# A change to a kernel

A Trainium2 kernel in raw Bass. Each change is traced through the code before it is run; then its result is given, and at the end why.

## The inputs

From the reference program:

~~~python
kernel_name = 'mk_gnn_ffn_d4_gnn_r8_9f68f3'
~~~

The reference program's inputs, by name, type and shape:

~~~text
x: float32 [2500, 256]
src: int32 [80000]
dst: int32 [80000]
L0_gnn_W_l: float32 [256, 256]
L0_gnn_W_r: float32 [256, 256]
L0_gnn_b_r: float32 [256]
L0_ffn_Wr: float32 [256, 8]
L0_ffn_br: float32 [8]
L0_ffn_W1: float32 [8, 256, 512]
L0_ffn_b1: float32 [8, 512]
L0_ffn_W2: float32 [8, 512, 256]
L0_ffn_b2: float32 [8, 256]
L0_ffn_gamma: float32 [256]
L0_ffn_beta: float32 [256]
L1_gnn_W: float32 [256, 256]
L1_gnn_b: float32 [256]
L1_gnn_gamma: float32 [256]
L1_gnn_beta: float32 [256]
L1_ffn_router_w1: float32 [256, 128]
L1_ffn_router_b1: float32 [128]
L1_ffn_router_w2: float32 [128, 6]
L1_ffn_router_b2: float32 [6]
L1_ffn_expert_w1: float32 [6, 256, 256]
L1_ffn_expert_b1: float32 [6, 256]
L1_ffn_expert_w2: float32 [6, 256, 256]
L1_ffn_expert_b2: float32 [6, 256]
L1_ffn_expert_w3: float32 [6, 256, 256]
L1_ffn_expert_b3: float32 [6, 256]
L2_gnn_W1: float32 [256, 1024]
L2_gnn_b1: float32 [1024]
L2_gnn_W2: float32 [1024, 256]
L2_gnn_b2: float32 [256]
L2_ffn_gamma: float32 [256]
L2_ffn_beta: float32 [256]
L2_ffn_Wr: float32 [256, 8]
L2_ffn_br: float32 [8]
L2_ffn_W1: float32 [8, 256, 512]
L2_ffn_b1: float32 [8, 512]
L2_ffn_W2: float32 [8, 512, 256]
L2_ffn_b2: float32 [8, 256]
L3_gnn_W: float32 [256, 64]
L3_gnn_Wl: float32 [4, 64]
L3_gnn_Wr: float32 [4, 64]
L3_gnn_b: float32 [64]
L3_ffn_Wr: float32 [256, 8]
L3_ffn_br: float32 [8]
L3_ffn_W1: float32 [8, 256, 256]
L3_ffn_b1: float32 [8, 256]
L3_ffn_g1: float32 [8, 256]
L3_ffn_be1: float32 [8, 256]
L3_ffn_m1: float32 [8, 256]
L3_ffn_v1: float32 [8, 256]
L3_ffn_W2: float32 [8, 256, 256]
L3_ffn_b2: float32 [8, 256]
L3_ffn_g2: float32 [8, 256]
L3_ffn_be2: float32 [8, 256]
L3_ffn_m2: float32 [8, 256]
L3_ffn_v2: float32 [8, 256]
L3_ffn_Wo: float32 [8, 256, 256]
L3_ffn_bo: float32 [8, 256]
~~~

## The kernel

This version passes the check below. Parts that the changes do not touch are left out, as marked.

~~~python
from contextlib import ExitStack
import concourse.bass as bass
from concourse import mybir
F32 = mybir.dt.float32
F32R = mybir.dt.float32r
F16 = mybir.dt.float16
I32 = mybir.dt.int32
ALU = mybir.AluOpType
ACT = mybir.ActivationFunctionType
AX = mybir.AxisListType
P = 128
N = 2500
# ... lines 13 to 16 left out
BLK = 512
NB = NP // BLK
TB = BLK // P
# ... lines 20 to 50 left out
    def step(self, ins):
        ins.then_inc(self.sem, 1)
        self.n = self.n + 1
# ... lines 54 to 62 left out
def phase_setup(nc, m, x, src, dst):
# ... lines 64 to 85 left out
    ):
# ... lines 87 to 120 left out
        def _(dve):
# ... lines 122 to 161 left out
            dve.sem_inc(turned_rng, 1)
# ... lines 163 to 199 left out
def stats_steps(own, dve, st, mean, var, tmp, twice):
    own.step(dve.tensor_tensor(mean, st[:, :, 1], st[:, :, 4], ALU.add))
    own.step(dve.tensor_tensor(tmp, st[:, :, 1], st[:, :, 4], ALU.subtract))
    own.join(dve.tensor_tensor(var, st[:, :, 2], st[:, :, 5], ALU.add))
    own.step(dve.tensor_scalar(mean, mean, 0.5, None, ALU.mult))
    own.step(dve.tensor_scalar(var, var, 1.0 / D, None if twice else EPS, ALU.mult, *(() if twice else (ALU.add,))))
    own.join(dve.tensor_tensor(tmp, tmp, tmp, ALU.mult))
    own.join(dve.scalar_tensor_tensor(var, tmp, 0.25, var, ALU.mult, ALU.add))
    if twice:
        own.join(dve.tensor_scalar(var, var, 1.0 + EPS, EPS * EPS, ALU.mult, ALU.add))
RSQRT_SEED = 1597463007.0
def pool_norm(own, pool, st, mean, var, tmp, rstd, off, twice=False, scale=None):
    own.step(pool.tensor_tensor(mean, st[:, :, 1], st[:, :, 4], ALU.add))
    own.step(pool.tensor_tensor(tmp, st[:, :, 1], st[:, :, 4], ALU.subtract))
    own.join(pool.tensor_tensor(var, st[:, :, 2], st[:, :, 5], ALU.add))
    own.step(pool.tensor_scalar(mean, mean, 0.5, None, ALU.mult))
# ... lines 216 to 223 left out
    own.join(pool.tensor_copy(rstd.bitcast(I32), tmp))
    for _ in range(3):
        own.join(pool.tensor_tensor(tmp, rstd, rstd, ALU.mult))
        own.join(pool.tensor_tensor(tmp, tmp, var, ALU.mult))
        own.join(pool.tensor_scalar(tmp, tmp, -0.5, 1.5, ALU.mult, ALU.add))
        own.join(pool.tensor_tensor(rstd, rstd, tmp, ALU.mult))
    if scale is not None:
        own.join(pool.tensor_tensor(rstd, rstd, scale, ALU.mult))
    own.join(pool.tensor_tensor(tmp, mean, rstd, ALU.mult))
    own.join(pool.tensor_scalar(off, tmp, -1.0, None, ALU.mult))
def prepare(nc, m, mats, all_stored, ahead):
# ... lines 235 to 265 left out
    ):
        @block.sync
        def _(sp):
# ... lines 269 to 272 left out
            sp.sem_inc(written, 1)
# ... lines 274 to 340 left out
        def _(dve):
# ... lines 342 to 347 left out
            dve.sem_inc(root, 1)
# ... lines 349 to 406 left out
def phase_counts(nc, m, mats):
    sem = nc.alloc_semaphore
    built, slot_free = sem("onehots_built"), sem("onehots_used")
    x_own, want_root, root = sem("x_stats"), sem("x_var"), sem("x_root")
# ... lines 411 to 414 left out
    with (
        nc.sbuf_tensor("x_st", [P, NT, 6], F32) as x_st,
        nc.sbuf_tensor("x_stat", [P, 3, NT], F32) as x_stat,
# ... lines 418 to 420 left out
    ):
# ... lines 422 to 427 left out
        ):
# ... lines 429 to 439 left out
            def _(dve):
# ... lines 441 to 465 left out
                mean, var, tmp = (x_stat[:, i, :] for i in range(3))
                for t in range(NT):
                    own.step(dve.bn_stats(x_st[:, t, :], m.x[:, t, :]))
                dve.wait_ge(x_own, NT)
                stats_steps(own, dve, x_st, mean, var, tmp, False)
                dve.sem_inc(want_root, 1)
# ... lines 472 to 476 left out
            def _(pe):
                regs = [pe.alloc_register(f"strip_units{i}") for i in range(GT * QS)]
                need, at, inside = unit_registers(pe, "pe")
                pe.sem_inc(slot_free, SR)
# ... lines 481 to 528 left out
            def _(act):
                act.sem_inc(low_out, 4)
                act.sem_inc(row_out, 2)
# ... lines 532 to 539 left out
                def copy_row(t, u, b, stored):
# ... lines 541 to 543 left out
                    cut = slice(b * BLK, (b + 1) * BLK)
                    act.activation(row[:, u, :, cut], tps[:, (u + b) % 2, :, :], ACT.Copy,
# ... lines 546 to 567 left out
                act.wait_ge(want_root, 1)
# ... lines 569 to 599 left out
def phase_norm(nc, m, name, src, out, outT=None, gamma=None, beta=None, scale=None, finish=None, kept=None, twice=False,
               ahead=None):
    sem = nc.alloc_semaphore
    dve_own, want_root, root, rooted, normed, ready = (
        sem(f"{name}_{s}") for s in ("dve", "want_root", "root", "rooted", "normed", "ready"))
# ... lines 605 to 608 left out
    with (
        nc.sbuf_tensor(f"{name}_st", [P, NT, 6], F32) as st,
        nc.sbuf_tensor(f"{name}_mean", [P, NT], F32) as mean,
        nc.sbuf_tensor(f"{name}_var", [P, NT], F32) as var,
        nc.sbuf_tensor(f"{name}_tmp", [P, NT], F32) as tmp,
        nc.sbuf_tensor(f"{name}_off", [P, NT], F32) as off,
# ... lines 615 to 617 left out
    ):
# ... lines 619 to 637 left out
        def _(dve):
            own = Steps(dve, dve_own)
            for t in range(NT):
                dve.bn_stats(st[:, t, :], src[:, t, :]).then_inc(dve_own, 1)
            own.n = NT
            dve.wait_ge(dve_own, NT)
            stats_steps(own, dve, st, mean[:, :], var[:, :], tmp[:, :], twice)
            dve.tensor_copy(var[:, :], var[:, :]).then_inc(want_root, 1)
# ... lines 646 to 649 left out
            if by_act:
                dve.scalar_tensor_tensor(off[:, :], mean[:, :], -1.0, tmp[:, :], ALU.mult, ALU.mult).then_inc(rooted, 1)
            for b in range(NB):
                for t in range(b * TB, (b + 1) * TB):
                    if b not in by_act:
                        dve.tensor_scalar(out[:, t, :], src[:, t, :], mean[:, t:t + 1], tmp[:, t:t + 1],
# ... lines 656 to 672 left out
        def _(act):
            act.wait_ge(want_root, 1)
# ... lines 675 to 677 left out
            for b in by_act:
                for t in range(b * TB, (b + 1) * TB):
                    act.activation(out[:, t, :], src[:, t, :], ACT.Identity, bias=off[:, t:t + 1],
# ... lines 681 to 700 left out
def phase_gather(nc, m, name, y, kind, first, row=None, w=None, w_self=None, bias=None, gamma=None, beta=None, kept=None, ahead=None, bn=None):
# ... lines 702 to 706 left out
    with (
# ... lines 708 to 713 left out
        nc.sbuf_tensor(f"{name}_st", [P, 2, NT, 6], F32) as st,
        nc.sbuf_tensor(f"{name}_stat", [P, 2, 3, NT], F32) as stat,
        nc.sbuf_tensor(f"{name}_off", [P, NT], F32) as off,
# ... lines 717 to 724 left out
    ):
# ... lines 726 to 732 left out
        want_root, root, off_made, scaled, ready, turned, turned_out, affine_in, stored = (
            sem(f"{name}_{n}") for n in ("want_root", "root", "off_made", "scaled", "ready", "turned", "turned_out",
# ... lines 735 to 787 left out
        def _(pe):
# ... lines 789 to 797 left out
            for b in range(NB):
# ... lines 799 to 840 left out
                if kind == "mean":
# ... lines 842 to 862 left out
        def _(act):
            def take_root(b, i):
                act.wait_ge(want_root, b * ROOTS + i + 1)
                var = stat[:, i, 1, b * TB:(b + 1) * TB]
                act.activation(var, var, ACT.Sqrt).then_inc(root, 1)
            def norm_part(b):
                take_root(b, 0)
                if kind == "loop":
                    act.wait_ge(off_made, b + 1)
                    for t in range(b * TB, (b + 1) * TB):
                        act.activation(m.o[:, t, :], m.o[:, t, :], ACT.Identity, bias=off[:, t:t + 1],
                                       scale=stat[:, 0, 2, t:t + 1]).then_inc(scaled, 1)
                    take_root(b, 1)
# ... lines 876 to 887 left out
            for b in range(NB):
                act.wait_ge(lin_mm, b)
                if kind == "mean":
# ... lines 891 to 897 left out
        def _(dve):
# ... lines 899 to 905 left out
            def stats(b, i, src):
                cut = slice(b * TB, (b + 1) * TB)
                for t in range(b * TB, (b + 1) * TB):
                    own.step(dve.bn_stats(st[:, i, t, :], src[:, t, :]))
                dve.wait_ge(own.sem, own.n)
                mean, var, tmp = (stat[:, i, j, cut] for j in range(3))
                stats_steps(own, dve, st[:, i, cut, :], mean, var, tmp, False)
                dve.sem_inc(want_root, 1)
                dve.wait_ge(root, b * ROOTS + i + 1)
                own.join(dve.reciprocal(tmp, var))
                return mean, tmp
            def scale_x(b, i):
                for t in range(b * TB, (b + 1) * TB):
                    dve.tensor_scalar(x_out[:, t, :], m.x[:, t, :], stat[:, i, 0, t:t + 1], stat[:, i, 2, t:t + 1],
                                      ALU.subtract, ALU.mult).then_inc(ready, 1)
            def add_to_x(b):
                v, xv = part(m.o, b), part(m.x, b)
                mean, tmp = stats(b, 0, m.o)
                dve.scalar_tensor_tensor(off[:, b * TB:(b + 1) * TB], mean, -1.0, tmp, ALU.mult, ALU.mult).then_inc(off_made, 1)
# ... lines 925 to 930 left out
            for b in range(NB):
                if kind == "keep":
                    dve.wait_ge(agg_mm, b + 1)
                    cut = slice(b * BLK, (b + 1) * BLK)
                    dve.scalar_tensor_tensor(m.xT[:, :, cut], ps[:, :, :], AGG_SCALE,
                                             m.dinv_row[:, cut].unsqueeze(1).to_broadcast([P, DK, BLK]), ALU.mult,
                                             ALU.mult).then_inc(agg_out, 1)
                    if bn is not None and b == BN_AT:
# ... lines 939 to 941 left out
                        dve.sem_inc(bn_dve, 1)
                        for i in range(2):
                            own.join(dve.tensor_scalar(v_sb[:, i, 4, :], v_sb[:, i, 4, :], 1e-3, None, ALU.add))
                        dve.sem_inc(bn_dve, 1)
# ... lines 946 to 953 left out
                        dve.sem_inc(bn_dve, 1)
                    continue
                dve.wait_ge(lin_mm, b + 1)
                for q in range(TB):
                    t = b * TB + q
                    if kind == "mean":
# ... lines 960 to 1017 left out
def phase_routed(nc, m, name, kind, EX, wr, br, widths, mats, biases, bout, func, RB, held, wr1=None, br1=None):
# ... lines 1019 to 1028 left out
    NPT = NBK * RT
# ... lines 1030 to 1051 left out
    with ExitStack() as ctx:
        sb = lambda n, shape, dt=F32: ctx.enter_context(nc.sbuf_tensor(f"{name}_{n}", shape, dt))
# ... lines 1054 to 1059 left out
        with ExitStack() as wctx:
# ... lines 1061 to 1078 left out
            with ExitStack() as rctx:
                rb = lambda n, shape, dt=F32: rctx.enter_context(nc.sbuf_tensor(f"{name}_{n}", shape, dt))
# ... lines 1081 to 1109 left out
                put, get, off = (rb(n, [P, NPT]) for n in ("put", "get", "off"))
# ... lines 1111 to 1116 left out
                with nc.Block() as block:
# ... lines 1118 to 1232 left out
                    def _(dve):
                        own = Steps(dve, dve_own)
                        asked = [0]
                        def exp():
                            dve.sem_inc(want_exp, 1)
# ... lines 1238 to 1251 left out
                        if r.late:
                            own.join(dve.tensor_tensor(s.d, s.m2, s.m1, ALU.subtract))
                            dve.sem_inc(want_exp, 1)
# ... lines 1255 to 1283 left out
                        dve.sem_inc(hot_high, 1)
                        dve.tensor_tensor(highs[:, :, 1, :], hit[:, :, :],
                                          tile_no[:, :].unsqueeze(2).to_broadcast([P, 2 * NT, NPT]), ALU.mult)
                        for u in range(2):
                            cut = slice(u * NT, (u + 1) * NT)
                            dve.tensor_tensor(lows[:, cut, :], lo_no[:, :].unsqueeze(1).to_broadcast([P, NT, P]),
                                              flat_lo[:, cut].unsqueeze(2).to_broadcast([P, NT, P]),
# ... lines 1291 to 1299 left out
                        own.join(dve.scalar_tensor_tensor(off[:, :], put[:, :], float(P), trash[:, :], ALU.is_lt, ALU.mult))
                        own.step(dve.tensor_tensor(get[:, :], get[:, :], put[:, :], ALU.add))
                        own.join(dve.scalar_tensor_tensor(off[:, :], put[:, :], -float(P), off[:, :], ALU.add, ALU.add))
                        own.step(dve.tensor_scalar(get[:, :], get[:, :], float(P), 0.0, ALU.subtract, ALU.max))
                        own.join(dve.tensor_copy(r.put_i[:, :], off[:, :]))
                        own.join(dve.tensor_copy(r.get_i[:, :], get[:, :]))
            routed_blocks(nc, m, name, r, pair_w)
def routed_blocks(nc, m, name, r, pair_w):
# ... lines 1308 to 1332 left out
    with ExitStack() as ctx:
        sb = lambda n, shape, dt=F32: ctx.enter_context(nc.sbuf_tensor(f"{name}_{n}", shape, dt))
# ... lines 1335 to 1347 left out
        with nc.Block() as block:
# ... lines 1349 to 1391 left out
            def _(pe):
                expert = {}
                def side(i, s, b, k, cut):
                    if r.held and i == NH:
                        return r.w_parts[i][s][:, ds(expert[b], 1), k, cut].rearrange("p a n -> p (a n)")
                    return r.w_parts[i][s][:, b % 2, k, cut]
# ... lines 1398 to 1406 left out
                def layer(i, b):
# ... lines 1408 to 1410 left out
                    for f in range(FT[i]):
                        if b:
                            pe.wait_ge(h_act[i], (b - 1) * FT[i] + f + 1)
                        for k in range(KT[i]):
                            for j, (a, c) in enumerate(PARTS):
                                mm = pe.matmul(h_ps[i][:, f, 0:RB], side(i, a, b, k, slice(f * P, (f + 1) * P)),
# ... lines 1417 to 1419 left out
                def last(b):
# ... lines 1421 to 1427 left out
                    for q in range(RT):
# ... lines 1429 to 1431 left out
                        for k in range(KT[NH]):
                            for j, (a, c) in enumerate(PARTS):
                                mm = pe.matmul(y_ps[:, n % 2, q % YQ, :], h_parts[-1][c][:, b % 2, k, q * P:(q + 1) * P],
                                               side(NH, a, b, k, slice(0, D)), start=(k == 0 and j == 0),
# ... lines 1436 to 1474 left out
            def _(dve):
# ... lines 1476 to 1506 left out
                for b in range(HB):
# ... lines 1508 to 1515 left out
                    dve.sem_inc(summed[b], 1)
def phase_experts(nc, m, name, EX, func, widths, mats, biases, dest, picked=False, bn=None, loaded=0, dense=None, row=None, behind=None, closing=None):
# ... lines 1518 to 1526 left out
    y_mm, y_add = (sem(f"{name}_{s}") for s in ("y_mm", "y_add"))
# ... lines 1528 to 1536 left out
    if dense:
# ... lines 1538 to 1544 left out
        want_root, root = sem(f"{name}_want_root"), sem(f"{name}_root")
    with ExitStack() as ctx:
        sb = lambda n, shape, dt=F32: ctx.enter_context(nc.sbuf_tensor(f"{name}_{n}", shape, dt))
# ... lines 1548 to 1551 left out
        h_home = o_flat if dense else m.dinv_row if behind else xT_flat
# ... lines 1553 to 1561 left out
        if picked:
            r = Mem()
            wr_sb, br_sb = sb("wr", [P, DK, RX]), sb("br", [P, RX])
            lg, wd, mean = sb("lg", [P, 1, RX]), sb("wd", [P, 1, RX]), sb("mean", [P, DK])
# ... lines 1566 to 1582 left out
        if behind:
            gamma, beta, kept, wr, br = behind
            EX_R = wr.shape[1]
            (b_loaded, st_made, p_own, p_norm, d_own, d_norm, want_root, root, scaled, turned, turned_out, rows_ready, stored,
             lgT_made, lgT_out, back_made, turned_late) = (sem(f"{name}_{s}") for s in (
                 "b_loaded", "st_made", "p_own", "p_norm", "d_own", "d_norm", "want_root", "root", "scaled", "turned",
# ... lines 1589 to 1594 left out
            st, stat = m.wd[:, :, 0:6], m.deg_part[:, :, 0:5].rearrange("p t j -> p j t")
            lgT = m.dinv_row[0:EX_R, :]
            BY_POOL = NB - 2
# ... lines 1598 to 1601 left out
        if closing:
            c_gamma, c_scale, c_ahead = closing
            (g_in, c_ahead_in, c_own, c_pool, first_st, first_norm, sum_st, sum_norm, want_root, root, c_scaled) = (
                sem(f"{name}_{s}") for s in (
                    "g_in", "ahead_in", "c_own", "c_pool", "first_st", "first_norm", "sum_st", "sum_norm", "want_root", "root",
# ... lines 1607 to 1609 left out
            BY_POOL = NB - 2
            def c_cut(lo, hi):
                cut = slice(lo * TB, hi * TB)
                return [c_st[:, cut, :]] + [c_stat[:, i, cut] for i in range(5)]
# ... lines 1614 to 1633 left out
        def load_pair(eng, e2):
            for u in range(2):
# ... lines 1636 to 1640 left out
                if isinstance(e2, int) and not picked and u < loaded:
                    eng.sem_inc(w_in[u], 16 * NL)
                elif isinstance(e2, int) and dense and u == 0:
                    for i in range(NL):
                        eng.dma_start(w_sb[i][:, u, :, :], mats[i](e)).then_inc(w_first[i], 16)
                    eng.sem_inc(w_in[u], 16 * NL)
# ... lines 1647 to 1662 left out
        def _(sp):
# ... lines 1664 to 1669 left out
            if behind:
# ... lines 1671 to 1696 left out
        def _(pool):
# ... lines 1698 to 1700 left out
            if behind:
                own = Steps(pool, p_own)
                for b in range(BY_POOL):
                    cut = slice(b * TB, (b + 1) * TB)
                    pool.wait_ge(st_made, b + 1)
                    pool_norm(own, pool, st[:, cut, :], *(stat[:, i, cut] for i in range(5)), twice=True)
                    pool.sem_inc(p_norm, 1)
# ... lines 1708 to 1712 left out
            if closing:
                own = Steps(pool, c_pool)
                for b in range(BY_POOL + 1):
                    if b < BY_POOL:
                        pool.wait_ge(first_st, b + 1)
                        pool_norm(own, pool, *c_cut(b, b + 1))
                        pool.sem_inc(first_norm, 1)
                    if b:
                        pool.wait_ge(sum_st, b)
                        pool_norm(own, pool, *c_cut(b - 1, b), scale=c_scale[:, (b - 1) * TB:b * TB])
                        pool.sem_inc(sum_norm, 1)
# ... lines 1724 to 1728 left out
        def _(pe):
# ... lines 1730 to 1758 left out
            def last(e2, v, routing=False):
# ... lines 1760 to 1766 left out
                for q in range(TB):
# ... lines 1768 to 1774 left out
                    pe.wait_ge(y_add, n * TB + (q + 1))
# ... lines 1776 to 1819 left out
            def pair(e2, more, routing=False):
                for v in range(per_pair):
                    if NH == 2:
                        layer1(e2, v)
                    if routing and v:
                        pe.wait_ge(y_add, v * TB + TB)
# ... lines 1826 to 1853 left out
            pe.sem_inc(y_mm, YC)
            if NH == 2:
                pe.sem_inc(h_mm[1], HC)
            if dense:
                turn_x(0)
                turn_x(1)
            layer0(0, 0)
            if dense:
                logits(0)
                turn_x(2)
            if pairs > 1:
                if dense:
                    pair(0, True, True)
                with pe.Fori(1 if dense else 0, pairs - 1) as e2:
                    pair(e2, True)
            pair(pairs - 1, False)
            if behind:
                def behind_turn(b):
                    if b < BY_POOL:
                        pe.wait_ge(rows_ready, b + 1)
                    else:
                        pe.wait_ge(scaled, (b + 1) * TB)
                    if b >= 2:
                        pe.wait_ge(turned_out, (b - 1) * DK)
                    for k in range(DK):
                        for q in range(TB):
                            mm = pe.transpose(turned_at(b, k)[:, q * P:(q + 1) * P], m.o[:, b * TB + q, k * P:(k + 1) * P],
                                              m.ident[:, :])
                        mm.then_inc(turned, 1)
                def behind_logits(b):
                    if b < BY_POOL:
                        pe.wait_ge(turned_out, (b + 1) * DK)
                    else:
                        pe.wait_ge(turned_late, (b - BY_POOL + 1) * DK)
                    if b >= 2:
                        pe.wait_ge(lgT_out, b - 1)
                    for k in range(DK):
                        mm = pe.matmul(y_ps[0:EX_R, b % 2, :], wr_sb[:, k, :], m.xT[:, k, b * BLK:(b + 1) * BLK],
                                       start=(k == 0), stop=(k == DK - 1))
                    mm.then_inc(lgT_made, 1)
                def behind_back(b):
                    pe.wait_ge(lgT_out, b + 1)
                    for t in range(b * TB, (b + 1) * TB):
                        mm = pe.transpose(y_ps[:, 2, t * EX_R:(t + 1) * EX_R], lgT[:, t * P:(t + 1) * P], m.ident[0:EX_R, 0:EX_R])
                    mm.then_inc(back_made, 1)
                pe.wait_ge(h_act[0], (per_pair + 1) * FT[0])
# ... lines 1900 to 1918 stand in the diff
            for i in range(NH):
                act.sem_inc(h_act[i], FT[i])
            def hidden(i, e2, v):
                u, b = v // NB, v % NB
                n = e2 * per_pair + v
                if i == NH - 1:
                    act.wait_ge(y_mm, n * TB + (YC - TB))
                else:
                    act.wait_ge(h_mm[i + 1], n * FT[i + 1] + (HC - FT[i + 1]))
                if b == 0:
                    act.wait_ge(b_in[u], (e2 + 1) * (16 * NH))
                for f in range(FT[i]):
                    act.wait_ge(h_mm[i], n * FT[i] + (f + 1 + (HC if i else 0)))
                    bias = b_sb[i][:, u, 0, f:f + 1]
                    scale = 1.0 if bn is None else b_sb[i][:, u, 1, f:f + 1]
                    act.wait_ge(h_low[i], n * FT[i] + (f + 1))
                    w = width(b)
                    act.activation(h_sb[i][:, f, 0:w], h_ps[i][:, f, 0:w], func, bias=bias, scale=scale)
                    act.activation(h_parts[i][0][:, v % 2, f, 0:w], h_ps[i][:, f, 0:w], func, bias=bias,
                                   scale=scale).then_inc(h_act[i], 1)
            def high_weights(e2, u, layers=range(NL), first=False):
                if not first:
                    act.wait_ge(w_in[u], (e2 + 1) * (16 * NL))
                for i in layers:
                    if first:
                        act.wait_ge(w_first[i], 16)
                    act.activation(w_parts[i][0][:, u, :, :], w_sb[i][:, u, :, :], ACT.Copy).then_inc(w_high[u], 1)
            def high_x(b):
                cut = slice(b * BLK, (b + 1) * BLK)
                if dense:
                    act.wait_ge(x_turned, b + 1)
                    act.activation(x_part(0, b), turned_x(b), ACT.Copy).then_inc(x_high, 1)
                    return
                act.activation(x_parts[0][:, :, cut], m.xT[:, :, cut], ACT.Copy).then_inc(x_high, 1)
            def scale_rows(b):
                if b < BY_POOL:
                    act.wait_ge(p_norm, b + 1)
                else:
                    act.wait_ge(d_norm, b - BY_POOL + 1)
                for t in range(b * TB, (b + 1) * TB):
                    act.activation(m.o[:, t, :], m.x[:, t, :], ACT.Identity, bias=stat[:, 4, t:t + 1],
                                   scale=stat[:, 3, t:t + 1]).then_inc(scaled, 1)
            def take_root(b):
                var = stat[:, 1, b * TB:(b + 1) * TB]
                act.wait_ge(want_root, b - BY_POOL + 1)
                act.activation(var, var, ACT.Sqrt).then_inc(root, 1)
# ... lines 1965 to 1970 left out
            def closing_root(i):
                var = c_cut(*((3, 4), (4, 5), (3, 5))[i])[2]
                act.wait_ge(want_root, i + 1)
# ... lines 1974 to 1978 left out
            def behind_out(b):
                act.wait_ge(lgT_made, b + 1)
                act.activation(lgT[:, b * BLK:(b + 1) * BLK], y_ps[0:EX_R, b % 2, :], ACT.Identity, bias=br_sb).then_inc(lgT_out, 1)
# ... lines 1982 to 1990 left out
            def pair(e2, more, routing=False):
                for v in range(per_pair):
# ... lines 1993 to 2010 left out
                    if behind and 0 <= v - NB - 1 < BY_POOL:
                        scale_rows(v - NB - 1)
                    if closing and 0 <= v - NB - 2 < BY_POOL - 1:
# ... lines 2014 to 2021 left out
            if picked:
                act.activation(x_parts[0][:, 1, 0:N], m.xT[:, 1, 0:N], ACT.Copy, accum_out=mean[:, 1:2]).then_inc(x_high, 1)
                act.activation(x_parts[0][:, 0, 0:N], m.xT[:, 0, 0:N], ACT.Copy).then_inc(x_high, 1)
                for i, ap in enumerate((lg[:, :, :], lg[:, :, :], r.d)):
                    act.wait_ge(want_exp, i + 1)
                    act.activation(ap, ap, ACT.Exp).then_inc(exped, 1)
                act.wait_ge(r_pe, 2)
                act.activation(w_row[0:RX, :], y_ps[0:RX, 1, D:D + P], ACT.Copy).then_inc(w_turned, 1)
            if dense:
                high_weights(0, 0, (0,), True)
                high_x(0)
                high_x(1)
                high_weights(0, 0, range(1, NL), True)
            else:
                if not picked:
                    high_x(0)
                high_weights(0, 0)
            if dense:
                act.wait_ge(r_loaded, 32)
                act.activation(wr_parts[0][:, :, :], wr_sb[:, :, :], ACT.Copy).then_inc(wr_high, 1)
            elif not picked:
                for b in range(1, NB):
                    high_x(b)
            if not dense:
                act.wait_ge(x_low, NB)
            hidden(0, 0, 0)
            if dense:
                copy_logits(0)
                high_x(2)
                tail_root(act, m, want_root, root, NT - TB, NT)
            if pairs > 1:
                if dense:
                    pair(0, True, True)
                with act.Fori(1 if dense else 0, pairs - 1) as e2:
                    pair(e2, True)
            pair(pairs - 1, False)
            if closing:
                act.wait_ge(sum_norm, BY_POOL)
                scale_sums(range((BY_POOL - 1) * TB, BY_POOL * TB))
                closing_root(1)
                closing_root(2)
                act.wait_ge(c_scaled, 1)
                scale_sums(range(BY_POOL * TB, BY_POOL * TB + TB))
            if behind:
                act.wait_ge(b_loaded, 96)
# ... lines 2067 to 2078 stand in the diff
            if not picked:
                dve.sem_inc(y_add, TB)
            for i in range(NH):
                dve.sem_inc(h_low[i], FT[i])
            own = Steps(dve, sem(f"{name}_dve"))
            if picked:
                r_own = Steps(dve, r_dve)
                asked = [0]
                def exp():
                    dve.sem_inc(want_exp, 1)
                    asked[0] += 1
                    dve.wait_ge(exped, asked[0])
                L, no = lg[:, :, :], m.expert_no[:, 0:1, 0:RX]
                r_own.join(dve.tensor_reduce(mean[:, 0:1], m.xT[:, 0, 0:N], AX.X, ALU.add))
                dve.wait_ge(x_high, 1)
                r_own.join(dve.tensor_scalar(mean[:, :], mean[:, :], 1.0 / N, None, ALU.mult))
                dve.tensor_copy(mean_w[:, :, :], mean[:, :].unsqueeze(2).to_broadcast([P, DK, P])).then_inc(mean_in, 1)
                dve.wait_ge(r_loaded, 48)
                dve.wait_ge(r_pe, 1)
                r_own.join(dve.tensor_tensor(L, y_ps[:, 0:1, D:D + RX], br_sb[:, :].unsqueeze(1), ALU.add))
                softmax_steps(r_own, dve, exp, L, r.m1, r.tmp, 1, RX)
                capacity = float(-(-N * 5 // (4 * RX)))
                r_own.join(dve.tensor_scalar(r.rest, L, float(N), None, ALU.mult))
                r_own.join(dve.reciprocal(r.rest, r.rest))
                r_own.join(dve.tensor_scalar(r.rest, r.rest, capacity, 1.0, ALU.mult, ALU.min))
                r_own.join(dve.tensor_tensor(L, L, r.rest, ALU.mult))
                softmax_steps(r_own, dve, exp, L, r.m1, r.tmp, 1, RX)
                top2_picks(r_own, dve, L, r, no, 1, RX)
                r_own.step(dve.tensor_scalar(m.picks[0:1, 0:1], r.i1[0:1, :], 8.0, None, ALU.add))
                r_own.join(dve.tensor_scalar(m.picks[0:1, 1:2], r.i2[0:1, :], 8.0, None, ALU.add))
                dve.sem_inc(picks_made, 1)
                top2_weights(r_own, dve, exp, r)
                r_own.step(dve.tensor_tensor(r.hot1, r.hot1, r.w1.unsqueeze(2).to_broadcast([P, 1, RX]), ALU.mult))
                r_own.step(dve.tensor_copy(m.pair_w[:, 0:1], r.w1))
                r_own.step(dve.tensor_copy(m.pair_w[:, 1:2], r.w2))
                r_own.join(dve.tensor_tensor(r.hot2, r.hot2, r.w2.unsqueeze(2).to_broadcast([P, 1, RX]), ALU.mult))
                dve.tensor_tensor(wd[:, :, :], r.hot1, r.hot2, ALU.add).then_inc(w_ready, 1)
                dve.wait_ge(x_high, 2)
            def x_rest(b):
                cut = slice(b * BLK, b * BLK + (width(b) if picked else BLK))
                if not picked:
                    dve.wait_ge(x_high, b + 1)
# ... lines 2121 to 2123 left out
                dve.tensor_tensor(x_parts[1][:, :, cut], m.xT[:, :, cut], x_parts[0][:, :, cut].bitcast(F32),
# ... lines 2125 to 2133 left out
            def last_stats():
                x_own = Steps(dve, x_dve)
                for t in range(NT - TB, NT):
                    x_own.step(dve.bn_stats(m.tail_st[:, t, :], m.x[:, t, :]))
                dve.wait_ge(x_dve, x_own.n)
                tail_norm(x_own, dve, m, want_root, root, NT - TB, NT)
# ... lines 2140 to 2151 left out
            else:
                if not picked:
                    x_rest(0)
                    low_weights(dve, 0, 0, 0, first_low)
                for b in range(0 if picked else 1, NB):
                    x_rest(b)
            r_own = Steps(dve, r_dve) if dense else None
            def route(i):
                lo, hi = (TB * b for b in ROUTED[i])
                L, T, at = lg[:, lo:hi, :], hi - lo, top[:, lo:hi]
                raw = y_ps[:, BACK[i], 0:T * EX].rearrange("p (t e) -> p t e", e=EX)
                wide = lambda a: a.unsqueeze(2).to_broadcast([P, T, EX])
                dve.wait_ge(logits_made, i + 1)
                r_own.join(dve.tensor_reduce(at, raw, AX.X, ALU.max))
                r_own.join(dve.tensor_tensor(L, raw, wide(at), ALU.subtract))
                dve.sem_inc(logits_read, 1)
                dve.sem_inc(want_exp, 1)
                dve.wait_ge(exped, i + 1)
                r_own.join(dve.tensor_reduce(at, L, AX.X, ALU.add))
                r_own.join(dve.reciprocal(at, at))
                dve.tensor_tensor(m.wd[:, lo:hi, :], L, wide(at), ALU.mult).then_inc(w_ready, 1)
                dve.wait_ge(w_ready, i + 1)
            def add_biases(v):
                lo, hi = mixed_tiles(v)
                dve.wait_ge(mixed, v - MIX_AT[0] + 1)
                for at in range(lo, hi, TB):
                    d = dest[:, at:at + TB, :]
                    half = D if at == lo else 0
                    ins = dve.tensor_tensor(d, y_ps[:, :, half:half + D], d, ALU.add)
                ins.then_inc(added, 1)
                dve.wait_ge(added, v - MIX_AT[0] + 1)
            if picked:
                low_weights(dve, 0, 0, 0, first_low)
                dve.wait_ge(mixed, 1)
                for b in range(NB):
                    v = dest[:, b * TB:(b + 1) * TB, :]
                    dve.tensor_tensor(v, v, y_ps[:, 2, D:2 * D].unsqueeze(1).to_broadcast([P, TB, D]), ALU.add)
                dve.sem_inc(y_add, TB)
            def low(i, e2, v):
                n = e2 * per_pair + v
                for f in range(FT[i]):
                    dve.wait_ge(h_act[i], (n + 1) * FT[i] + (f + 1))
# ... lines 2194 to 2210 stand in the diff
            def affine_rows(b):
                v = tiles(m.o, b)
                ga, be = (gb[:, i:i + 1, :].to_broadcast([P, TB, D]) for i in range(2))
                dve.wait_ge(b_loaded, 96)
                dve.wait_ge(scaled, (b + 1) * TB)
                if b >= BY_POOL:
                    dve.wait_ge(turned, (b + 1) * DK)
                n_own.join(dve.tensor_tensor(v, v, ga, ALU.mult))
                dve.tensor_tensor(v, v, be, ALU.add).then_inc(rows_ready, 1)
            def turned_late_rows(b):
                for k in range(DK):
                    dve.wait_ge(turned, b * DK + k + 1)
                    dve.tensor_scalar(m.xT[:, k, b * BLK:(b + 1) * BLK], turned_at(b, k), gT[:, 0, k:k + 1], gT[:, 1, k:k + 1],
                                      ALU.mult, ALU.add).then_inc(turned_late, 1)
            def stat_of(i, t):
                return c_stat[:, i, t:t + 1]
            def sum_rows(t):
                n_own.join(dve.scalar_tensor_tensor(m.o[:, t, :], m.o[:, t, :], stat_of(0, t), c_gb, ALU.subtract, ALU.mult))
                n_own.step(dve.scalar_tensor_tensor(m.x[:, t, :], m.o[:, t, :], stat_of(3, t), m.x[:, t, :], ALU.mult, ALU.add))
            def sum_stats(b):
                dve.wait_ge(c_own, n_own.n)
                for t in range(b * TB, (b + 1) * TB):
                    n_own.step(dve.bn_stats(c_st[:, t, :], m.x[:, t, :]))
                dve.wait_ge(c_own, n_own.n)
                dve.sem_inc(sum_st, 1)
            def closing_steps(lo, hi):
                st, mean, var, tmp, rstd, off = c_cut(lo, hi)
                stats_steps(n_own, dve, st, mean, var, tmp, False)
                dve.sem_inc(want_root, 1)
            def closing_rstd(i, lo, hi):
                st, mean, var, tmp, rstd, off = c_cut(lo, hi)
                dve.wait_ge(root, i + 1)
                n_own.join(dve.reciprocal(rstd, var))
            def closing_tile(b, q):
                t = b * TB + q
                dve.wait_ge(y_add, (NB + b) * TB + q + 1 + TB)
                n_own.step(dve.bn_stats(c_st[:, t, :], m.o[:, t, :]))
                if b == 0 and q == 0:
                    dve.wait_ge(g_in, 16)
                    dve.wait_ge(row_added, NB)
                if b and q == 0 and b <= BY_POOL:
                    dve.wait_ge(first_norm, b)
                if b:
                    sum_rows(t - TB)
            def closing_block(b):
                dve.wait_ge(c_own, n_own.n)
                dve.sem_inc(first_st, 1)
                if b == BY_POOL:
                    closing_steps(b, b + 1)
                if 1 <= b <= BY_POOL:
                    sum_stats(b - 1)
                if b == BY_POOL:
                    closing_rstd(0, b, b + 1)
                if b > BY_POOL:
                    closing_steps(b, b + 1)
                    sum_stats(b - 1)
                    closing_rstd(1, b, b + 1)
                    for q in range(TB):
                        sum_rows(b * TB + q)
                    sum_stats(b)
                    closing_steps(b - 1, b + 1)
                    st, mean, var, tmp, rstd, off = c_cut(b - 1, b + 1)
                    closing_rstd(2, b - 1, b + 1)
                    n_own.join(dve.tensor_tensor(rstd, rstd, c_scale[:, (b - 1) * TB:(b + 1) * TB], ALU.mult))
                    dve.scalar_tensor_tensor(off, mean, -1.0, rstd, ALU.mult, ALU.mult).then_inc(c_scaled, 1)
                    for t in range(b * TB, (b + 1) * TB):
                        dve.tensor_scalar(m.xn[:, t, :], m.x[:, t, :], stat_of(0, t), stat_of(3, t), ALU.subtract, ALU.mult)
            n_own = Steps(dve, d_own) if behind else Steps(dve, c_own) if closing else None
            def pair(e2, more, routing=False):
                for v in range(per_pair):
                    u, b = v // NB, v % NB
                    n = e2 * per_pair + v
                    if routing and v in MIX_AT:
                        add_biases(v)
                    if NH == 2:
                        low(1, e2, v)
                    if routing and v == 1:
                        x_rest(3)
                        x_rest(4)
                    if v + 1 < per_pair:
                        low(0, e2, v + 1)
                    elif more:
                        low(0, e2 + 1, 0)
                    if routing and v in (0, 2):
                        route(v // 2)
                    for q in range(TB):
                        t = b * TB + q
                        dve.wait_ge(y_mm, n * TB + (q + 1 + YC))
                        tokens = min(P, width(b) - q * P)
                        if picked:
                            w = m.pair_w[0:tokens, u:u + 1]
                        elif dense:
                            w = m.wd[0:tokens, t, ds(e2 * 2 + u, 1)]
                        else:
                            w = m.ones[0:tokens, 0:1]
                        dve.scalar_tensor_tensor(dest[0:tokens, t, :], y_ps[0:tokens, q, 0:D], w, dest[0:tokens, t, :], ALU.mult,
                                                 ALU.add).then_inc(y_add, 1)
                        if closing and u:
# ... lines 2309 to 2324 stand in the diff
                    n_own.join(dve.tensor_copy(m.wd[:, :, :], y_ps[:, 2, 0:NT * EX_R].rearrange("p (t e) -> p t e", e=EX_R)))
            low(0, 0, 0)
            if dense:
                x_rest(2)
                scale_x(3)
                last_stats()
                scale_x(4)
            if pairs > 1:
                if dense:
                    pair(0, True, True)
                with dve.Fori(1 if dense else 0, pairs - 1) as e2:
                    pair(e2, True)
            pair(pairs - 1, False)
def tail_norm(own, dve, m, want_root, root, lo, hi):
    mean, var, tmp, scale = (m.tail_stat[:, i, lo:hi] for i in range(4))
    stats_steps(own, dve, m.tail_st[:, lo:hi, :], mean, var, tmp, False)
    dve.sem_inc(want_root, 1)
    dve.wait_ge(root, 1)
    own.join(dve.reciprocal(scale, var))
def tail_root(act, m, want_root, root, lo, hi):
    var = m.tail_stat[:, 1, lo:hi]
    act.wait_ge(want_root, 1)
    act.activation(var, var, ACT.Sqrt).then_inc(root, 1)
def phase_attention(nc, m, b):
    H = HEADS
    GRP = 2
    IT = H // GRP * NB
    QN = NT // 4
    RING, ARING = 13, 4
    first = N - (NT - 1) * P
    CAP = EXP_TOP - 3.0
    sem = nc.alloc_semaphore
    w_in, xl_mm, xl_out, el_mm, el_out, el_kept, xl_done, own_sem, consts = (
        sem(f"att_{n}") for n in ("w_in", "xl_mm", "xl_out", "el_mm", "el_out", "el_kept", "xl_done", "dve", "consts"))
    peaks, peaks_turned, peak_diag, peak_mm, picked, placed, spare_mm, ask, told = (
        sem(f"att_{n}") for n in ("peaks", "peaks_turned", "peak_diag", "peak_mm", "picked", "placed", "spare_mm", "ask",
                                  "told"))
    weighted, high_done = sem("att_weighted"), sem("att_high")
    table_in = sem("att_table_in")
    late_made, late_high, late_low = sem("att_late_made"), sem("att_late_high"), sem("att_late_low")
    masked, used, plain_a, used_plain, evicted, acc_read, fin_done, exp_done, tail = (
        sem(f"att_{n}") for n in ("masked", "mask_used", "plain_a", "plain_used", "evicted", "acc_read", "fin",
# ... lines 2367 to 2369 left out
    want_root, root = sem("att_want_root"), sem("att_root")
    el_in = [sem(f"att_el_in{i}") for i in range(2)]
    with ExitStack() as ctx:
# ... lines 2373 to 2381 left out
        S = sb("masked", [P, RING, BLK], F32R)
# ... lines 2383 to 2404 left out
        HALF = NT // 2
# ... lines 2406 to 2416 left out
        with nc.Block() as block:
# ... lines 2418 to 2476 left out
            def _(act):
                act.activation(pen[:, 0:1], m.ones[:, 0:1], ACT.Exp).then_inc(table_in, 1)
                for c in range(NB):
                    cut = slice(c * BLK, (c + 1) * BLK)
                    act.wait_ge(xl_mm, c + 1)
                    act.activation(xlT[:, cut], ps[0:DO, c % 2, :], ACT.Copy).then_inc(xl_out, 1)
                    act.wait_ge(el_mm, c + 1)
                    act.activation(el_row[:, cut], ps[0:H, 2 + c % 2, :], ACT.Copy).then_inc(el_out, 1)
# ... lines 2485 to 2491 left out
            def _(dve):
# ... lines 2493 to 2503 left out
                for c in range(NB):
                    dve.wait_ge(xl_done, c + 1)
                    cut = slice(c * TB, (c + 1) * TB)
                    pair = ps[:, 4 + c % 2, TB * DO:TB * (DO + 2 * H)].rearrange("p (t i h) -> p t i h", i=2, h=H)
                    own.step(dve.tensor_copy(xe[:, cut, H:H + DO], ps[:, 4 + c % 2, 0:TB * DO].rearrange("p (t d) -> p t d", d=DO)))
                    own.step(dve.tensor_copy(el[:, cut, :], pair[:, :, 0, :]))
                    dve.tensor_copy(xe[:, cut, 0:H], pair[:, :, 1, :]).then_inc(placed, 1)
# ... lines 2511 to 2530 left out
                dve.sem_inc(ask, 4)
# ... lines 2532 to 2548 left out
        with nc.Block() as block:
# ... lines 2550 to 2561 left out
            def _(dve):
# ... lines 2563 to 2574 left out
                def finish(it):
# ... lines 2576 to 2591 left out
                    dve.sem_inc(acc_read, 1)
# ... lines 2593 to 2613 left out
                def late_lows(i):
                    dve.wait_ge(late_high, i + 1)
                    n, cut = 2 * GRP + i // 2, slice(i % 2 * HALF, (i % 2 + 1) * HALF)
                    dve.tensor_tensor(low_home(n)[:, cut, :], late[:, :, :], high(n)[:, cut, :].bitcast(F32),
# ... lines 2618 to 2631 left out
                def stats(lo, hi):
                    for t in range(lo, hi):
                        own.step(dve.bn_stats(m.tail_st[:, t, :], m.x[:, t, :]))
                EARLY = (NB - 1) * TB
                stats(0, 9)
                for i, _s in enumerate(finish(IT - 1)):
                    if i == 9:
                        stats(9, EARLY)
                    if i == 11:
                        dve.wait_ge(own.sem, own.n)
                        tail_norm(own, dve, m, want_root, root, 0, EARLY)
            @block.scalar
            def _(act):
# ... lines 2645 to 2700 left out
                tail_root(act, m, want_root, root, 0, (NB - 1) * TB)
# ... lines 2702 to 2733 left out
def phase_store(nc, m, out):
    stored = nc.alloc_semaphore("stored")
# ... lines 2736 to 2742 left out
def program(nc, i, out, upto=99):
# ... lines 2744 to 2747 left out
    with ExitStack() as ctx:
        def sb(name, shape, dt=F32):
            return ctx.enter_context(nc.sbuf_tensor(name, shape, dt))
        m.x = sb("x_tok", [P, NT, D])
# ... lines 2752 to 2779 left out
        m.xn_rows = nc.dram_tensor("xn_rows", (NP, D), F32, kind="Internal").ap()
# ... lines 2781 to 2807 left out
        phases = [
            lambda: phase_setup(nc, m, i["x"], i["src"], i["dst"]),
            lambda: phase_counts(nc, m, [(i["L0_gnn_W_l"], m.wl), (i["L0_gnn_W_r"], m.wr), (i["L1_gnn_W"], m.wg)]),
            lambda: phase_gather(nc, m, "g0", m.xn, "mean", first0, None, m.wl, m.wr, i["L0_gnn_b_r"]),
# ... lines 2812 to 2825 left out
            lambda: phase_experts(nc, m, "e2", 2, ACT.Gelu, [FH],
                                  mats2, [lambda e: per_partition(i["L2_gnn_b1"][e * FH:(e + 1) * FH])], m.x, loaded=2,
                                  behind=(i["L2_ffn_gamma"], i["L2_ffn_beta"], m.xn_rows, i["L2_ffn_Wr"], i["L2_ffn_br"])),
# ... lines 2829 to 2860 left out
~~~

## The check

Each version is built for the chip and then run in the instruction-level simulator with its race detector on. The run must end, and the outputs must be finite and agree with the reference within bounds. A version can fail by a data race, a semaphore race, a deadlock, NaN or inf, wrong values, a read of memory that it has not written, or a refusal by the build. The simulator fills memory that was never written with NaN and refuses most reads of bytes that still belong to an earlier tile.

## Change 1, to the kernel above

~~~diff
--- before.py
+++ after.py
@@ -1900,19 +1900,19 @@
                 pe.wait_ge(b_loaded, 96)
                 behind_turn(0)
                 behind_turn(1)
+                behind_turn(2)
                 pe.wait_ge(y_add, (per_pair + 1) * TB)
                 behind_logits(0)
-                behind_turn(2)
+                behind_turn(3)
                 behind_logits(1)
+                behind_logits(2)
+                behind_turn(4)
                 behind_back(0)
-                behind_logits(2)
-                behind_turn(3)
+                behind_logits(3)
                 behind_back(1)
+                behind_logits(4)
                 behind_back(2)
-                behind_logits(3)
-                behind_turn(4)
                 behind_back(3)
-                behind_logits(4)
                 behind_back(4)
         @block.scalar
         def _(act):
@@ -2067,12 +2067,11 @@
                 take_root(3)
                 scale_rows(3)
                 turned_rows(0)
+                take_root(4)
                 turned_rows(1)
-                take_root(4)
-                behind_out(0)
                 scale_rows(4)
                 turned_rows(2)
-                for b in range(1, NB):
+                for b in range(NB):
                     behind_out(b)
         @block.vector
         def _(dve):
@@ -2194,17 +2193,21 @@
                     w = width(v % NB)
                     dve.tensor_tensor(h_parts[i][1][:, v % 2, f, 0:w], h_sb[i][:, f, 0:w],
                                       h_parts[i][0][:, v % 2, f, 0:w].bitcast(F32), ALU.subtract).then_inc(h_low[i], 1)
+            def tile_stats(b, q):
+                t = b * TB + q
+                dve.wait_ge(y_add, (NB + b) * TB + q + 1 + TB)
+                n_own.step(dve.bn_stats(st[:, t, :], m.x[:, t, :]))
             def block_stats(b):
-                for t in range(b * TB, (b + 1) * TB):
-                    dve.wait_ge(y_add, (NB + b) * TB + t % TB + 1 + TB)
-                    n_own.step(dve.bn_stats(st[:, t, :], m.x[:, t, :]))
                 dve.wait_ge(d_own, n_own.n)
                 dve.sem_inc(st_made, 1)
+                if b >= BY_POOL:
+                    cut = slice(b * TB, (b + 1) * TB)
+                    mean, var, tmp, rstd, off = (stat[:, i, cut] for i in range(5))
+                    stats_steps(n_own, dve, st[:, cut, :], mean, var, tmp, True)
+                    dve.sem_inc(want_root, 1)
             def own_norm(b):
                 cut = slice(b * TB, (b + 1) * TB)
                 mean, var, tmp, rstd, off = (stat[:, i, cut] for i in range(5))
-                stats_steps(n_own, dve, st[:, cut, :], mean, var, tmp, True)
-                dve.sem_inc(want_root, 1)
                 dve.wait_ge(root, b - BY_POOL + 1)
                 n_own.join(dve.reciprocal(rstd, var))
                 dve.scalar_tensor_tensor(off, mean, -1.0, rstd, ALU.mult, ALU.mult).then_inc(d_norm, 1)
@@ -2309,16 +2312,19 @@
                             closing_tile(b, q)
                     if closing and u:
                         closing_block(b)
+                        if behind and u:
+                            tile_stats(b, q)
+                            if b == NB - 1 and q == 1:
+                                affine_rows(BY_POOL - 1)
+                                own_norm(BY_POOL)
                     if behind and u:
                         block_stats(b)
-                        if b == 3:
-                            own_norm(3)
-                        if 1 <= b <= BY_POOL:
+                        if 1 <= b < BY_POOL:
                             affine_rows(b - 1)
                 if behind:
                     own_norm(4)
+                    turned_late_rows(3)
                     affine_rows(3)
-                    turned_late_rows(3)
                     turned_late_rows(4)
                     affine_rows(4)
                     dve.wait_ge(back_made, NB)
~~~

### Trace

1. The diff, hunk by hunk.
- PE tail: reorders `behind_turn`, `behind_logits` and `behind_back` for blocks 0 to 4. Touched: semaphores `rows_ready`, `scaled`, `turned`, `turned_out`, `turned_late`, `lgT_made`, `lgT_out`, `back_made`; PSUM `y_ps[:, 0..2]` and the `turned_at` banks.
- ACT tail: `take_root(4)` moves before `turned_rows(1)`, and `behind_out(0)` joins the loop after `turned_rows(2)`. Touched: `want_root`, `root`, `turned_out`, `lgT_out`.
- DVE definitions: the `bn_stats` loop leaves `block_stats` for a new `tile_stats(b, q)`. `stats_steps` and the `want_root` increment move from `own_norm` into `block_stats` for b >= BY_POOL. Touched: `st`, `stat`, `d_own`, `st_made`, `want_root`.
- DVE `pair`: adds calls of `tile_stats`, `affine_rows(BY_POOL - 1)` and `own_norm(BY_POOL)`; removes `own_norm(3)` and the b = 3 trip of `affine_rows`; puts `turned_late_rows(3)` before `affine_rows(3)`.

2. Constants. `NB` is 5 (the tail names blocks 0 to 4, and `BY_POOL = NB - 2` goes with `own_norm(3)`), so BY_POOL is 3 and TB is 512/128 = 4. The printed call with `behind` is "e2". It passes `loaded=2, behind=(...)` and closes there, so `closing` keeps its default `None`. With two experts it is one pair of `per_pair` = 10 trips (`u, b = v // NB, v % NB`), v = 5..9 having u = 1.

3. Where do the new calls sit? The lines after the q loop read `if closing and u:`, then `closing_block(b)`, then `if behind and u:` with `tile_stats(b, q)` under it. The first is at 20 columns; `closing_block(b)` and the new `if behind and u:` are both at 24. The new block is therefore nested under `if closing and u:`, after the q loop, and not inside `for q in range(TB)`. For "e2", `closing` is `None`, so the Python branch is not taken. No instruction of `tile_stats`, `affine_rows(2)` or `own_norm(3)` from that block is ever emitted. The following `if behind and u:` at 20 columns still emits `block_stats(b)`.

4. DVE trips by hand, u = 1.
- v = 5, b = 0: `block_stats(0)` waits `d_own` >= `n_own.n`, which is 0 as no step has been counted, then `st_made` goes to 1. `1 <= 0` fails.
- v = 6, b = 1: `st_made` 2, then `affine_rows(0)` waits `scaled` >= 4 and gives `rows_ready` 1.
- v = 7, b = 2: `st_made` 3, then `affine_rows(1)` waits `scaled` >= 8 and gives `rows_ready` 2.
- v = 8, b = 3: `st_made` 4, `stats_steps` for block 3, `want_root` 1. `1 <= 3 < 3` fails and no `own_norm(3)` follows.
- v = 9, b = 4: `st_made` 5, `stats_steps`, `want_root` 2.
- After the loop: `own_norm(4)` starts with `dve.wait_ge(root, b - BY_POOL + 1)`, that is root >= 2.

5. Can root reach 2? ACT's tail runs `take_root(3)` (want_root >= 1, root becomes 1), then `scale_rows(3)`, which for b = 3 runs `act.wait_ge(d_norm, b - BY_POOL + 1)`, that is d_norm >= 1. The printed increment of `d_norm` is the last line of `own_norm`. The only `own_norm` emitted is `own_norm(4)`, and DVE is held at its first wait. ACT reaches `take_root(4)` only after `scale_rows(3)` and `turned_rows(0)`. So DVE waits for root = 2 from ACT while ACT waits for d_norm = 1 from DVE. Each queue issues in order, so no timing lets either go on.

6. Is there another producer? `root` is raised for `behind` by `take_root`, called for 3 and 4; `closing_root` and `tail_root` belong to the other modes. PE offers no way out: `behind_turn(2)` waits `rows_ready` >= 3 and the count is 2 without `affine_rows(2)`. DVE, ACT and PE end up parked, which confirms the finding from a second side.

7. What is read before the hang? `st` is `m.wd[:, :, 0:6]`, and its producer in this phase was `bn_stats`, now missing. Pool's `pool_norm(own, pool, st[:, cut, :], ...)` after `st_made` >= 1 therefore reads whatever `m.wd` held. Earlier writers of `m.wd`, if any, lie in left-out phases: the printed ones are the final copy of this phase and `route` of the dense mode, whose place in the phase list is not shown. If nobody wrote it, this is a read of unwritten memory that comes before the hang. The printed lines do not decide it.

8. Does losing the `y_add` wait matter too? The old `bn_stats` waited `y_add` before `st_made`, so ACT's `scale_rows(b)` reading `m.x` through `p_norm` came after the DVE adds into `m.x`. Now `st_made` is raised with no wait on those adds. A sequencer increment is not a completion signal: the Trainium skill's PSUM page says the sequencer waits only for dispatch. At v = 6 ACT's `scale_rows(0)` reads tiles 0 to 3, written at v = 5. `hidden(0, 0, 7)` needs `y_mm` only through v = 5, and PE's wait there covers the adds of v = 4. So that read has no printed order with the last adds. ACT's lines 1993 to 2010 are left out, so another wait could exist. In practice, Pool's long chain lets the adds finish first.

9. The remaining reorderings. PE: `behind_turn(3)` waits `scaled` >= 16 and `turned_out` >= 2*DK, and precedes `behind_logits(1)`. `turned_out` rises in `turned_rows`, which does not need logits, so the order alone makes no cycle. `behind_logits(2)` waits `lgT_out` >= 1, met by `behind_out(0)` after `turned_rows(2)`; that waits on `turned`, which PE raised earlier.

10. DVE: `turned_late_rows(3)` before `affine_rows(3)` reads the PSUM transposes after `turned` passes 3*DK + k + 1. `affine_rows(3)` then waits `turned` >= 4*DK before overwriting `m.o`, so the overwrite stays behind the transposes. These moves close, and no operand changes engine or memory, so nothing there invites a build refusal.

11. Weighing. The nesting under `if closing and u:` drops `own_norm(3)`, and the cycle root = 2 / d_norm = 1 between DVE and ACT holds on every schedule. The stale or unwritten `m.wd` read and the lost order on `m.x` come earlier in time, but each depends on lines not printed. The forecast is that the run stops in a deadlock of DVE, ACT and PE at the end of "e2".

Verdict before the run: it deadlocks (chance of passing: 2 in 100).

### Result

The version failed with a data race.

~~~text
RaceCondition: Single-core race (core 0)
READ(x_tok) without proper synchronization with prior op WRITE(x_tok) which is DVE instruction #1553, but this READ is only synchronized with DVE instructions through #1552.
Prior Instruction I-19822 : DVE TensorScalarPtr wait:S[e2_y_mm]>=26 out=[dt.float32@x_tok_set:[[5120, 128], [1, 256]]] in=[dt.float32@e2_yps_set:[[2048, 128], [1, 256]], dt.float32@ones_set:[[128, 128], [1, 1]], dt.float32@x_tok_set:[[5120, 128], [1, 256]]] op0=AluOpType.mult reverse0=False op1=AluOpType.add reverse1=False apply_transpose=False is_tensor_scalar_addr=False is_scalar_tensor_tensor=True is_tensor_tensor_scan=False negate_second_output=False  update:S[e2_y_add]++1
Current Instruction I-19624 : ACT Activation wait:S[e2_p_norm]>=1 out=[dt.float32@e1o_tok_set:[[5120, 128], [1, 256]]] in=[dt.float32@x_tok_set:[[5120, 128], [1, 256]], dt.float32@deg_part_set+4:[[100, 128], [5, 1]], dt.float32@deg_part_set+3:[[100, 128], [5, 1]], 0] func=ActivationFunctionType.Identity  update:S[e2_scaled]++1
~~~

## Trying a fix

Steps 3 and 8 found it: `tile_stats` sits under `if closing and u:`, so "e2" emits none. `st_made` then covers no final `y_add` wait, and ACT's `e2_p_norm` >= 1 leads its `x_tok` read to DVE #1552, before add #1553. Tile statistics must follow each add inside the `q` loop.

~~~diff
--- before.py
+++ after.py
@@ -2311,6 +2311,4 @@
                         if closing and u:
                             closing_tile(b, q)
-                    if closing and u:
-                        closing_block(b)
                         if behind and u:
                             tile_stats(b, q)
@@ -2318,4 +2316,6 @@
                                 affine_rows(BY_POOL - 1)
                                 own_norm(BY_POOL)
+                    if closing and u:
+                        closing_block(b)
                     if behind and u:
                         block_stats(b)
~~~

Each `tile_stats` now waits for its own add, and `block_stats` joins all four before `st_made`, so Pool and ACT follow the writes. `own_norm(3)` waits for root 1, whose request came at b = 3, and supplies d_norm 1; `own_norm(4)` supplies 2. `affine_rows(2)` gives `rows_ready` 3 for `behind_turn(2)`. The reordered tail closes by its counts. The remaining risk is a left-out ACT wait or a PSUM layout behind `turned_at`, which makes success likely but not certain. Chance of passing: 88 in 100.

The patched version passed the check.

The run passed, so `tile_stats(b, q)` inside the q loop cures the fault, and the version was not run on a chip. The patch gives up no part of the change. It also emits `affine_rows(BY_POOL - 1)` and `own_norm(BY_POOL)`, whose absence steps 5 and 6 traced to a deadlock. The run does not show that deadlock, and no reordering was tested alone. The message does not say that the wait on `e2_p_norm` is what orders ACT after DVE #1552, as the text before the patch has it; an earlier wait of ACT, such as `act.wait_ge(h_low[i], ...)` in `hidden`, can give that order.

## Why change 1 failed

The deciding rule is the one of the Trainium skill's PSUM page that step 8 names: an increment by the sequencer shows dispatch and not completion. `dve.sem_inc(st_made, 1)` therefore orders nothing after the adds unless a wait of DVE for them or an explicit drain comes first.

Before the change `block_stats` waited on `y_add` ahead of each `bn_stats`, and then on `d_own` for all of them, so `st_made` rose only after both.

A chip would be harmed. The order is missing there too, though the delay through Pool may hide it (not run). The statistics are also never computed, and the end hangs (not run).

The trace in hindsight. Step 8 reached the reported fault, but then went wrong with "In practice, Pool's long chain lets the adds finish first". Duration orders nothing, and the check runs a race detector. Step 11 ranked the deadlock first although this unordered pair is met earlier, with the adds of v = 5 against a wait after v = 9. The removed `dve.wait_ge(y_add, ...)`, with `dve.wait_ge(d_own, n_own.n)` left waiting for 0, was enough to put the race first.

The cycle of steps 4 and 5 follows from the code but was not reached (not run). The patched version does not have it: `own_norm(BY_POOL)` is emitted at b = 4, q = 1. The message names no unwritten read of `m.wd` as step 7 feared; the patched version writes `st` before `st_made`.

To carry over. When a wait and its producer move into a block under a mode flag, check that the flag is set in the call that needs them, then follow every semaphore raised without that wait to its readers. Rank a missing order by program position, not by how long the other engine probably takes.
